# Attention phase: PSUM bank selection for score passes and side jobs, and the cross-engine ordering rules for accesses to the shared seven-bank PSUM tile

A Trainium2 kernel in Tile, reviewed for correctness before it was run.

## The reference

~~~python
import numpy as np
import jax
import jax.numpy as jnp
def _softmax(x, axis=-1):
    return jax.nn.softmax(x, axis=axis)
def _gelu(x):
    return jax.nn.gelu(x, approximate=True)
def _silu(x):
    return jax.nn.silu(x)
def _sigmoid(x):
    return jax.nn.sigmoid(x)
def _layernorm(x, axis=-1, eps=1e-05):
    m = jnp.mean(x, axis=axis, keepdims=True)
    v = jnp.var(x, axis=axis, keepdims=True)
    return (x - m) / jnp.sqrt(v + eps)
def _scatter_add(tgt, idx, src, axis=0):
    return tgt.at[idx].add(src)
def _segment_sum(src, seg, n):
    return jax.ops.segment_sum(src, seg, n)
kernel_name = 'mk_sandwich_d1_jaxref_r4_8b3aa0'
def setup_inputs(seed: int=0):
    np.random.seed(seed)
    _w = jnp.asarray
    def _L0_attn_setup():
        import jax, jax.numpy as jnp
        import numpy as np
        HEADS = 16
        def _binarize(W):
            alpha = jnp.mean(jnp.abs(W), axis=tuple(range(1, W.ndim)), keepdims=True)
            B = W + jax.lax.stop_gradient(jnp.sign(W) - W)
            return alpha * B
        def _binlinear(x, W, b):
            Wb = _binarize(W)
            return jnp.einsum('btc,oc->bto', x, Wb) + b
        key = jax.random.key(seed)
        ks = jax.random.split(key, 9)
        dim = 256
        B, T = (4, 512)
        inp = {'x': jax.random.normal(ks[0], (B, T, dim), jnp.float32), 'Wq': jax.random.normal(ks[1], (dim, dim), jnp.float32) * 0.02, 'bq': jax.random.normal(ks[2], (dim,), jnp.float32) * 0.02, 'Wk': jax.random.normal(ks[3], (dim, dim), jnp.float32) * 0.02, 'bk': jax.random.normal(ks[4], (dim,), jnp.float32) * 0.02, 'Wv': jax.random.normal(ks[5], (dim, dim), jnp.float32) * 0.02, 'bv': jax.random.normal(ks[6], (dim,), jnp.float32) * 0.02, 'Wp': jax.random.normal(ks[7], (dim, dim), jnp.float32) * 0.02, 'bp': jax.random.normal(ks[8], (dim,), jnp.float32) * 0.02}
        return inp
    _L0_attn_in = _L0_attn_setup()
    def _L0_ffn_setup():
        import jax, jax.numpy as jnp
        import numpy as np
        D_IN, D_HID = (256, 1024)
        def _ternary(key, shape):
            return jax.random.randint(key, shape, -1, 2).astype(jnp.float32)
        def _tlin(x, w, s):
            return jnp.einsum('bsi,oi->bso', x, w) * s
        key = jax.random.key(seed)
        ks = jax.random.split(key, 12)
        inv = lambda fan: 1.0 / np.sqrt(fan).astype(np.float32)
        return {'x': jax.random.normal(ks[0], (4, 512, D_IN), dtype=jnp.float32), 'w1_w': _ternary(ks[1], (D_HID, D_IN)), 'w1_s': jax.random.uniform(ks[2], (D_HID,), dtype=jnp.float32) * inv(D_IN), 'w2_w': _ternary(ks[3], (D_HID, D_IN)), 'w2_s': jax.random.uniform(ks[4], (D_HID,), dtype=jnp.float32) * inv(D_IN), 'h1_w': _ternary(ks[5], (D_HID, D_HID)), 'h1_s': jax.random.uniform(ks[6], (D_HID,), dtype=jnp.float32) * inv(D_HID), 'h2_w': _ternary(ks[7], (D_HID, D_HID)), 'h2_s': jax.random.uniform(ks[8], (D_HID,), dtype=jnp.float32) * inv(D_HID), 'w3_w': _ternary(ks[9], (D_IN, D_HID)), 'w3_s': jax.random.uniform(ks[10], (D_IN,), dtype=jnp.float32) * inv(D_HID)}
    _L0_ffn_in = _L0_ffn_setup()
    _d = {'L0_attn_x': _L0_attn_in['x'], 'L0_attn_Wq': _L0_attn_in['Wq'], 'L0_attn_bq': _L0_attn_in['bq'], 'L0_attn_Wk': _L0_attn_in['Wk'], 'L0_attn_bk': _L0_attn_in['bk'], 'L0_attn_Wv': _L0_attn_in['Wv'], 'L0_attn_bv': _L0_attn_in['bv'], 'L0_attn_Wp': _L0_attn_in['Wp'], 'L0_attn_bp': _L0_attn_in['bp'], 'L0_ffn_w1_w': _L0_ffn_in['w1_w'], 'L0_ffn_w1_s': _L0_ffn_in['w1_s'], 'L0_ffn_w2_w': _L0_ffn_in['w2_w'], 'L0_ffn_w2_s': _L0_ffn_in['w2_s'], 'L0_ffn_h1_w': _L0_ffn_in['h1_w'], 'L0_ffn_h1_s': _L0_ffn_in['h1_s'], 'L0_ffn_h2_w': _L0_ffn_in['h2_w'], 'L0_ffn_h2_s': _L0_ffn_in['h2_s'], 'L0_ffn_w3_w': _L0_ffn_in['w3_w'], 'L0_ffn_w3_s': _L0_ffn_in['w3_s']}
    _x0 = _d['L0_attn_x']
    _d['L0_attn_x'] = jax.random.normal(jax.random.fold_in(jax.random.key(seed), 1), (4, 1024, 256), dtype=_x0.dtype)
    del _x0
    return _d
def reference(L0_attn_x, L0_attn_Wq, L0_attn_bq, L0_attn_Wk, L0_attn_bk, L0_attn_Wv, L0_attn_bv, L0_attn_Wp, L0_attn_bp, L0_ffn_w1_w, L0_ffn_w1_s, L0_ffn_w2_w, L0_ffn_w2_s, L0_ffn_h1_w, L0_ffn_h1_s, L0_ffn_h2_w, L0_ffn_h2_s, L0_ffn_w3_w, L0_ffn_w3_s):
    def _L0_attn_ref(x, Wq, bq, Wk, bk, Wv, bv, Wp, bp):
        import jax, jax.numpy as jnp
        import numpy as np
        HEADS = 16
        def _binarize(W):
            alpha = jnp.mean(jnp.abs(W), axis=tuple(range(1, W.ndim)), keepdims=True)
            B = W + jax.lax.stop_gradient(jnp.sign(W) - W)
            return alpha * B
        def _binlinear(x, W, b):
            Wb = _binarize(W)
            return jnp.einsum('btc,oc->bto', x, Wb) + b
        B, T, C = x.shape
        H = HEADS
        Dh = C // H
        scale = Dh ** (-0.5)
        def split_heads(t):
            return t.reshape(B, T, H, Dh).transpose(0, 2, 1, 3)
        q = split_heads(_binlinear(x, Wq, bq))
        k = split_heads(_binlinear(x, Wk, bk))
        v = split_heads(_binlinear(x, Wv, bv))
        att = jnp.einsum('bhtd,bhsd->bhts', q, k) * scale
        att = jax.nn.softmax(att, axis=-1)
        y = jnp.einsum('bhts,bhsd->bhtd', att, v)
        y = y.transpose(0, 2, 1, 3).reshape(B, T, C)
        return _binlinear(y, Wp, bp)
    def _L0_ffn_ref(x, w1_w, w1_s, w2_w, w2_s, h1_w, h1_s, h2_w, h2_s, w3_w, w3_s):
        import jax, jax.numpy as jnp
        import numpy as np
        D_IN, D_HID = (256, 1024)
        def _ternary(key, shape):
            return jax.random.randint(key, shape, -1, 2).astype(jnp.float32)
        def _tlin(x, w, s):
            return jnp.einsum('bsi,oi->bso', x, w) * s
        h = jax.nn.silu(_tlin(x, w1_w, w1_s)) * _tlin(x, w2_w, w2_s)
        h = jax.nn.gelu(_tlin(h, h1_w, h1_s), approximate=False)
        h = jax.nn.gelu(_tlin(h, h2_w, h2_s), approximate=False)
        return _tlin(h, w3_w, w3_s)
    x = L0_attn_x
    x = x + _layernorm(_L0_attn_ref(_layernorm(x, axis=-1), L0_attn_Wq, L0_attn_bq, L0_attn_Wk, L0_attn_bk, L0_attn_Wv, L0_attn_bv, L0_attn_Wp, L0_attn_bp), axis=-1)
    x = x + _layernorm(_L0_ffn_ref(_layernorm(x, axis=-1), L0_ffn_w1_w, L0_ffn_w1_s, L0_ffn_w2_w, L0_ffn_w2_s, L0_ffn_h1_w, L0_ffn_h1_s, L0_ffn_h2_w, L0_ffn_h2_s, L0_ffn_w3_w, L0_ffn_w3_s), axis=-1)
    return x
_drawn_inputs = setup_inputs
def setup_inputs(seed=0):
    import zlib
    import numpy as np
    out = dict(_drawn_inputs(seed))
    spreads = {}
    factors = {'L0_attn_Wq': 5.113, 'L0_attn_bq': 8.0, 'L0_attn_Wk': 4.958, 'L0_attn_bk': 8.0}
    for name, (base, spread) in spreads.items():
        noise = np.random.default_rng([zlib.crc32(name.encode()), seed]).standard_normal(out[name].shape)
        drawn = base * np.exp(spread * noise) if base else spread * noise
        out[name] = jnp.asarray(drawn.astype(out[name].dtype))
    for name, factor in factors.items():
        out[name] = (out[name] * factor).astype(out[name].dtype)
    return out
~~~

## The kernel before

This version failed with a data race:

~~~text
RaceCondition: Single-core race (core 0)
READ(xnT_0_188) without proper synchronization with prior op WRITE(xnT_0_188) which is Activation instruction #12, but this READ is only synchronized with Activation instructions through #11.
Prior Instruction I-193 : ACT TensorCopy wait:S[PE_49]>=8 out=[dt.float32@xnT_0_188_set:[[2048, 128], [1, 512]]] in=[dt.float32@through_95_set+1536:[[3584, 128], [1, 512]]]  update:S[Activation_49]++1
Current Instruction I-201 :  PE Matmult wait:S[DVE_49]>=31 out=[dt.float32@through_95_set+2560:[[3584, 128], [1, 512]]] in=[dt.float32@xnT_0_188_set:[[2048, 128], [1, 512]], dt.float32@wq_sb_96_set:[[512, 128], [1, 128]]] start_tensor_calc=True stop_tensor_calc=False tile_size=(128, 128) tile_position=(0, 0)  update:S[PE_49]++1
~~~

Parts that the change does not touch are left out, as marked.

~~~python
from contextlib import ExitStack
import concourse.bass as bass
import concourse.tile as tile
from concourse import mybir
from concourse._compat import with_exitstack
from concourse.masks import make_identity
F32 = mybir.dt.float32
F32R = mybir.dt.float32r
I32 = mybir.dt.int32
AF = mybir.ActivationFunctionType
ALU = mybir.AluOpType
AX = mybir.AxisListType
PSUM = bass.MemoryType.PSUM
SYNC = mybir.DependencyInfo(mybir.DependencyClass.Sync, mybir.DependencyReason.DATA)
P = 128
HEADS = 16
EPS = 1e-5
@with_exitstack
def sandwich_kernel(
    ctx: ExitStack,
    tc: tile.TileContext,
    x: bass.AP,
# ... lines 23 to 41 left out
):
    nc = tc.nc
    B, T, C = x.shape
    F = w1T.shape[1]
    KC = C // P
    NF = F // P
    DH = C // HEADS
    NG = HEADS // 4
    NT = T // P
    NQ = T // 512
    SCALE = DH ** -0.5
    assert DH == 16 and T == 1024 and C == 256
    const = ctx.enter_context(tc.tile_pool(name="const", bufs=1))
    small = ctx.enter_context(tc.tile_pool(name="small", bufs=4))
    x_sb = const.tile([P, B, NT, C], F32, tag="x", name="x_sb")
# ... lines 57 to 60 left out
    ident = const.tile([P, P], F32, tag="ident", name="ident")
    make_identity(nc, ident)
    s1_sb = const.tile([P, NF], F32, tag="s1", name="s1_sb")
    s2_sb = const.tile([P, NF], F32, tag="s2", name="s2_sb")
    sh1_sb = const.tile([P, NF], F32, tag="sh1", name="sh1_sb")
    sh2_sb = const.tile([P, NF], F32, tag="sh2", name="sh2_sb")
    s3_bc = const.tile([P, C], F32, tag="s3", name="s3_bc")
    w1_sb = const.tile([P, KC, F], F32R, tag="w1", name="w1_sb")
    w2_sb = const.tile([P, KC, F], F32R, tag="w2", name="w2_sb")
    h1a_sb = const.tile([P, NF // 2, F], F32R, tag="h1a", name="h1a_sb")
    fxnT_sb = [
        const.tile([P, KC, 512], F32R, tag=f"fxnT{i}", name=f"fxnT{i}_sb") for i in range(2)
    ]
    flag_sb = const.tile([1, 1], I32, tag="flag", name="flag_sb")
    wp_sb = const.tile([P, KC, C], F32, tag="wp", name="wp_sb")
    bz_bc = const.tile([P, C], F32, tag="bz", name="bz_bc")
    yT_last = const.tile([P, KC, 512], F32, tag="yTl", name="yT_last")
    row_ones_t = const.tile([1, P], F32, tag="row_ones_t", name="row_ones_t")
    nc.vector.memset(row_ones_t, 1.0)
    mhalf = const.tile([P, NT], F32, tag="mhalf", name="mhalf")
    nc.gpsimd.memset(mhalf, -0.5)
    def rstd(var, n, tag):
        ve = small.tile([P, n], F32, tag=f"ve{n}", name=f"ve_{tag}")
        nc.gpsimd.tensor_scalar(ve, var, EPS, None, ALU.add)
        rs = small.tile([P, n], F32, tag=f"rsp{n}", name=f"rsp_{tag}")
        nc.gpsimd.tensor_tensor(rs, ve, mhalf[:, :n], ALU.pow)
        return rs
    def stats(zs, tag):
        n = len(zs)
        mv = small.tile([P, n, 2], F32, tag=f"mvp{n}", name=f"mvp_{tag}")
        for i, z in enumerate(zs):
            st = small.tile([P, 6], F32, tag="bnst", name=f"bnstp_{tag}_{i}")
            nc.vector.bn_stats(st, z)
            nc.vector.bn_aggr(mv[:, i, :], st)
        return mv, rstd(mv[:, :, 1], n, tag)
    with ExitStack() as actx:
        ac = actx.enter_context(tc.tile_pool(name="ac", bufs=1))
        actx.enter_context(tc.manual_schedule())
        ps = actx.enter_context(tc.tile_pool(name="ps", bufs=1, space=PSUM))
        through = ps.tile([P, 7, 512], F32, tag="through", name="through")
        taken = [0]
        written, read = ({i: [] for i in range(7)} for _ in range(2))
        def bank():
            taken[0] += 1
            return taken[0] % 7
        def state(access, engine, after):
            for other in ("PE", "ACT", "DVE"):
                if other != engine:
                    tc.declare_no_dep(
                        access.ins, group=other, keep=after, reason="another bank"
                    )
            for earlier in after:
                tc.add_manual_dep(access.ins, earlier.name, SYNC, reason="the same bank")
            tc.add_to_no_dep_group(engine, access.ins)
        def put(b, access):
            state(access, "PE", read[b])
            if read[b]:
                written[b].clear()
                read[b] = []
            written[b].append(access.ins)
        def got(banks, engine, access):
            state(access, engine, [i for b in banks for i in written[b]])
            for b in banks:
                read[b].append(access.ins)
        wq_sb = ac.tile([P, KC, C], F32, tag="wq", name="wq_sb")
        wk_sb = ac.tile([P, KC, C], F32, tag="wk", name="wk_sb")
        wv_sb = ac.tile([P, KC, C], F32, tag="wv", name="wv_sb")
        bq_sb = ac.tile([P, KC], F32, tag="bq", name="bq_sb")
        bk_sb = ac.tile([P, KC], F32, tag="bk", name="bk_sb")
        avg = ac.tile([P, P], F32, tag="avg", name="avg")
        nc.vector.memset(avg, 1.0 / C)
        row_ones = ac.tile([P, 1], F32, tag="row_ones", name="row_ones")
        nc.vector.memset(row_ones, 1.0)
        ones_r = ac.tile([P, P], F32R, tag="ones_r", name="ones_r")
        nc.vector.tensor_scalar(ones_r, ident, 0.0, 1.0, ALU.mult, ALU.add)
        negmax = ac.tile([P, 4, 4, 32], F32, tag="negmax", name="negmax")
        nc.gpsimd.memset(negmax, 0.0)
        a2 = actx.enter_context(tc.tile_pool(name="a2", bufs=2))
        a3 = actx.enter_context(tc.tile_pool(name="a3", bufs=5))
        raw_w = {}
        for name, w in (("q", wqT), ("k", wkT), ("v", wvT), ("p", wpT)):
            raw_w[name] = a3.tile([P, 2, KC, C], F32, tag="e", name=f"raw_{name}")
            nc.scalar.dma_start(raw_w[name][:, 0], w.rearrange("(k p) o -> p k o", p=P))
        bv_cols = a3.tile([P, KC + 1, P], F32, tag="e", name="bv_cols", padded_shape=[P, 8, P])
        for dst, src in ((bq_sb, bq), (bk_sb, bk), (bv_cols[:, KC, 0:KC], bv)):
            nc.scalar.dma_start(dst, src)
        nc.scalar.dma_start(bz_bc, bp.partition_broadcast(P))
        warm = ac.tile([P, 1], F32, tag="warm", name="warm")
        nc.scalar.activation(warm, row_ones, AF.Exp)
        alpha_of = {}
        def magnitudes(name):
            w, mag = raw_w[name][:, 0], raw_w[name][:, 1]
            nc.scalar.activation(mag, w, AF.Abs)
            t = alpha_of[name] = bank()
            for i in range(KC):
                put(t, nc.tensor.matmul(
                    through[:, t, :C], avg, mag[:, i, :], start=(i == 0), stop=(i == KC - 1)
                ))
        def binarize(name, dst):
            w, sgn = raw_w[name][:, 0], raw_w[name][:, 1]
            alpha = a2.tile([P, 512], F32, tag="full", name=f"alpha_{name}")
            t = alpha_of.pop(name)
            got([t], "DVE", nc.vector.tensor_copy(alpha[:, :C], through[:, t, :C]))
            nc.vector.tensor_scalar(sgn, w, 0.0, None, ALU.is_lt)
            nc.vector.scalar_tensor_tensor(sgn, w, 0.0, sgn, ALU.is_gt, ALU.subtract)
            nc.vector.tensor_sub(sgn, sgn, w)
            nc.vector.tensor_add(sgn, w, sgn)
            for i in range(KC):
                nc.vector.tensor_mul(dst[:, i, :], sgn[:, i, :], alpha[:, :C])
        def projection_bias():
            nc.vector.tensor_copy(
                bv_cols[:, 0:KC, :], bv_cols[:, KC, 0:KC].unsqueeze(2).to_broadcast([P, KC, P])
            )
            t = bank()
            for i in range(KC):
                put(t, nc.tensor.matmul(
                    through[:, t, :C], bv_cols[:, i, :], wp_sb[:, i, :],
                    start=(i == 0), stop=(i == KC - 1),
                ))
            got([t], "DVE", nc.vector.tensor_add(bz_bc, bz_bc, through[:, t, :C]))
        def load_scales():
            for dst, src in ((s1_sb, s1), (s2_sb, s2), (sh1_sb, sh1), (sh2_sb, sh2)):
                nc.sync.dma_start(dst, src)
            nc.sync.dma_start(s3_bc, s3.partition_broadcast(P))
        LEAD = 2
        STEPS = NT
        BLOCKS = B * NG * NQ
        total = BLOCKS * STEPS
        pieces_of, q_of, k_of, nmT_of, v_of, xnT_of, yT_of, nm_of, e_of, y_of = (
            {} for _ in range(10)
        )
        yn = ac.tile([P, 16, 32], F32, tag="yn", name="yn")
        nc.gpsimd.memset(yn, 1.0)
        def batch_jobs(b):
            xn_of = {}
            mv_of = {}
            def measure(half):
                tiles = range(half * NT // 2, (half + 1) * NT // 2)
                mv_of[half] = stats([x_sb[:, b, n, :] for n in tiles], f"x{b}_{half}")
            def norm(half, engine):
                mv, rs = mv_of.pop(half)
                xn = a2.tile([P, NT // 2, C], F32, tag="xn", name=f"xn_{b}_{half}")
                for i in range(NT // 2):
                    engine.tensor_scalar(
                        xn[:, i, :], x_sb[:, b, half * NT // 2 + i, :], mv[:, i, 0:1],
                        rs[:, i : i + 1], ALU.subtract, ALU.mult,
                    )
                xn_of[half] = xn
            def turn(half, k):
                if (half, k) == (0, 0):
                    xnT_of[b] = ac.tile([P, KC, T], F32, tag="xnT", name=f"xnT_{b}")
                t = bank()
                for i in range(NT // 2):
                    put(t, nc.tensor.transpose(
                        through[:, t, bass.ts(i, P)], xn_of[half][:, i, bass.ts(k, P)], ident
                    ))
                got([t], "ACT", nc.scalar.copy(
                    xnT_of[b][:, k, bass.ts(half, 512)], through[:, t, :]
                ))
            def value(m):
                if m == 0:
                    v_of[b] = a2.tile([P, NT, HEADS + 1, DH + 1], F32, tag="v", name=f"v_{b}")
                    nc.gpsimd.memset(v_of[b][:, :, :, DH], 1.0)
                    nc.gpsimd.memset(v_of[b][:, :, HEADS, 0:DH], 1.0)
                t = bank()
                for i in range(2):
                    for k in range(KC):
                        put(t, nc.tensor.matmul(
                            through[:, t, bass.ts(i, C)],
                            xnT_of[b][:, k, bass.ts(2 * m + i, P)], wv_sb[:, k, :],
                            start=(k == 0), stop=(k == KC - 1),
                        ))
                got([t], "ACT", nc.scalar.copy(
                    v_of[b][:, 2 * m : 2 * m + 2, 0:HEADS, 0:DH],
                    through[:, t, :].rearrange("p (n h d) -> p n h d", n=2, d=DH),
                ))
            if b == 0:
                return measure, norm, turn, value
            def ahead(h):
                measure(h)
                norm(h, nc.gpsimd)
            return (
                [lambda h=h: ahead(h) for h in range(2)],
                [lambda h=h, k=k: turn(h, k) for h in range(2) for k in range(KC)],
                [lambda m=m: value(m) for m in range(NT // 2)],
            )
        def group_jobs(grp):
            b, c = divmod(grp, KC)
            def part(is_q, j, engine=nc.gpsimd):
                w, tag = (wq_sb, "q") if is_q else (wk_sb, "k")
                if j == 0:
                    pieces_of[grp, is_q] = [
                        ac.tile([P, T], F32R, tag=f"{tag}{i}", name=f"{tag}{i}_{grp}")
                        for i in range(2)
                    ]
                t = bank()
                for k in range(KC):
                    put(t, nc.tensor.matmul(
                        through[:, t, :], w[:, k, bass.ts(c, P)],
                        xnT_of[b][:, k, bass.ts(j, 512)],
                        start=(k == 0), stop=(k == KC - 1),
                    ))
                full = a2.tile([P, 512], F32, tag="full", name=f"full_{grp}_{is_q}_{j}")
                got([t], "ACT", nc.scalar.activation(
                    full, through[:, t, :], AF.Identity,
                    bias=(bq_sb if is_q else bk_sb)[:, c : c + 1], scale=SCALE if is_q else 1.0,
                ))
                hi, lo = (t[:, bass.ts(j, 512)] for t in pieces_of[grp, is_q])
                engine.tensor_copy(hi, full)
                engine.tensor_sub(lo, full, hi.bitcast(F32))
            if grp == 0:
                return part
            return [lambda i=i, j=j: part(i, j) for i in (True, False) for j in range(NQ)]
        def spread(u, queues=(nc.sync,)):
            grp, i = divmod(u, 2)
            q_of[u] = [
                a2.tile([P, T], F32R, tag=f"qs{n}", name=f"qs{n}_{u}") for n in range(2)
            ]
            k_of[u] = a2.tile([P, T], F32R, tag="ks", name=f"ks_{u}")
            for g in (2, 3, 0, 1):
                rows = slice(64 * i + 16 * g, 64 * i + 16 * g + 16)
                for half in range(2):
                    to = slice(32 * g + 16 * half, 32 * g + 16 * half + 16)
                    for dst, src in (
                        (q_of[u][0], pieces_of[grp, True][0]),
                        (q_of[u][1], pieces_of[grp, True][1]),
                        (k_of[u], pieces_of[grp, False][half]),
                    ):
                        queue = queues[half % len(queues)]
                        queue.dma_start(dst[to, :].bitcast(F32), src[rows, :].bitcast(F32))
        z_of = {}
        def project_jobs(b, half):
            def project(m):
                t = bank()
                for i in range(2):
                    for k in range(KC):
                        put(t, nc.tensor.matmul(
                            through[:, t, bass.ts(i, C)],
                            yT_of[b, half][:, k, bass.ts(2 * m + i, P)], wp_sb[:, k, :],
                            start=(k == 0), stop=(k == KC - 1),
                        ))
                if m == 0:
                    z_of[b, half] = a2.tile([P, NT // 2, C], F32, tag="xn", name=f"z_{b}_{half}")
                z = z_of[b, half][:, 2 * m : 2 * m + 2, :]
                got([t], "ACT", nc.scalar.copy(
                    z, through[:, t, :].rearrange("p (n c) -> p n c", n=2)
                ))
                for i in range(2):
                    nc.gpsimd.tensor_add(z[:, i, :], z[:, i, :], bz_bc)
            def finish():
                z = z_of[b, half]
                mv, rs = stats([z[:, i, :] for i in range(NT // 2)], f"z{b}_{half}")
                for i in range(NT // 2):
# ... lines 314 to 318 left out
                    nc.gpsimd.tensor_add(x_sb[:, b, n, :], x_sb[:, b, n, :], z[:, i, :])
            return [lambda m=m: project(m) for m in range(2)] + [finish]
        def middle_input():
            st = {}
            def norm():
                tiles = [x_sb[:, 0, i, :] for i in range(4)]
                mv, rs = stats(tiles, "m0")
                st["xn"] = a2.tile([P, NT // 2, C], F32, tag="xn", name="xn_m0")
                for i, t in enumerate(tiles):
                    nc.gpsimd.tensor_scalar(
                        st["xn"][:, i, :], t, mv[:, i, 0:1], rs[:, i : i + 1],
                        ALU.subtract, ALU.mult,
                    )
            def turn(k):
                t = bank()
                for i in range(4):
                    put(t, nc.tensor.transpose(
                        through[:, t, bass.ts(i, P)], st["xn"][:, i, bass.ts(k, P)], ident
                    ))
                hi, lo = (f[:, k, :] for f in fxnT_sb)
                got([t], "ACT", nc.scalar.copy(hi, through[:, t, :]))
                got([t], "DVE", nc.vector.tensor_sub(lo, through[:, t, :], hi.bitcast(F32)))
            return norm, turn
        def first_tile(a):
            blk, i = divmod(a, STEPS)
            return blk // NQ, blk, i // 2, i % 2
        def first_pass(a, g, t, n):
            u, blk, n4, j = first_tile(a)
            qt = (blk % NQ) * 4 + n4
            rows = slice(32 * g, 32 * g + 32)
            put(t, nc.tensor.matmul(
                through[:, t, :], q_of[u][n][rows, bass.ts(qt, P)],
                k_of[u][rows, bass.ts(j, 512)], start=(n == 0), stop=(n == 1),
            ))
        def first_max(a, banks, pair):
            u, blk, n4, j = first_tile(a)
            if blk not in nm_of:
                nm_of[blk] = a2.tile([P, 4, 2, 4], F32, tag="nm", name=f"nm_{blk}")
            lo, hi = banks
            got(banks, "DVE", nc.vector.tensor_reduce(
                nm_of[blk][:, n4, j, 2 * pair : 2 * pair + 2],
                through[:, lo : hi + 1 : hi - lo, :], AX.X, ALU.max, negate=True,
            ))
        def combine(blk):
            nm = nm_of.pop(blk)
            full = small.tile([P, 4, 4], F32, tag="nmfull", name=f"nmfull_{blk}")
            nc.vector.tensor_tensor(full, nm[:, :, 0, :], nm[:, :, 1, :], ALU.min)
            high = small.tile([P, 4, 4], F32R, tag="nmhigh", name=f"nmhigh_{blk}")
            nc.vector.tensor_copy(high, full)
            nc.vector.tensor_copy(negmax[:, :, :, 0], high.bitcast(F32))
            nc.vector.tensor_sub(negmax[:, :, :, 1], full, high.bitcast(F32))
        def shift(blk):
            t = bank()
            for i in range(4):
                put(t, nc.tensor.transpose(
                    through[:, t, bass.ts(i, P)],
                    negmax[:, i, :, :].rearrange("p g j -> p (g j)"),
                    ident,
                ))
            nmT_of[blk] = a2.tile([P, 512], F32R, tag="nmT", name=f"nmT_{blk}")
            got([t], "ACT", nc.scalar.copy(nmT_of[blk], through[:, t, :]))
        def second_pass(s, g, t, n):
            blk, kt = divmod(s, STEPS)
            u, qb = divmod(blk, NQ)
            rows = slice(32 * g, 32 * g + 32)
            if n < 2:
                lhs, rhs = k_of[u][rows, bass.ts(kt, P)], q_of[u][n][rows, bass.ts(qb, 512)]
            else:
                lhs, rhs = ones_r[rows, :], nmT_of[blk][rows, :]
            put(t, nc.tensor.matmul(through[:, t, :], lhs, rhs, start=(n == 0), stop=(n == 2)))
        def attend(s, part):
            blk, n = divmod(s, STEPS)
            b, g4 = divmod(blk // NQ, NG)
            if n == 0 and part == 0:
                y_of[blk] = ps.tile([P, 512], F32, tag="y", name=f"y_{blk}")
            cols = bass.ts(part, 256)
            for g in range(4):
                nc.tensor.matmul(
                    y_of[blk][32 * g : 32 * g + 32, cols],
                    v_of[b][:, n, :, :].rearrange("p h d -> p (h d)")[
                        :, bass.ds((4 * g4 + g) * (DH + 1), 32)
                    ],
                    e_of[s][g // 2][:, g % 2, cols],
                    start=(n == 0 and part == 0), stop=(n == STEPS - 1),
                    skip_group_check=True,
                )
        yt_of = {}
        def turn_y(blk):
            yt_of[blk] = a2.tile([P, 16, 32], F32, tag="yt", name=f"yt_{blk}")
            nc.vector.transpose(yt_of[blk].rearrange("p c f -> p (c f)"), y_of.pop(blk))
        def divide(blk):
            u, qb = divmod(blk, NQ)
            b, g4 = divmod(u, NG)
            if g4 == 0:
                yT_of[b, qb] = (
                    ac.tile([P, KC, 512], F32, tag=f"yT{qb}", name=f"yT{qb}_{b}")
                    if (b, qb) != (B - 1, NQ - 1) else yT_last
                )
            yt = yt_of.pop(blk)
            r = a2.tile([P, 16], F32, tag="r", name=f"r_{blk}")
            nc.vector.reciprocal(r, yt[:, :, DH])
# ... lines 420 to 429 left out
        beside_pe = []
        def place(at, job, on_pe=False):
            jobs.setdefault(at, []).append(job)
            if on_pe:
                beside_pe.append(at)
        first = -STEPS - LEAD
        for b in range(1, B):
            norms, turns, values = batch_jobs(b)
            at = b * NG * NQ * STEPS + first
            for i, job in enumerate(norms):
                place((at - 26 + 2 * i, 0), job)
            for i, job in enumerate(turns):
                place((at - 18 + i // 2, i % 2), job, True)
            for i, job in enumerate(values):
                place((at + 4 + i // 2, i % 2), job, True)
        for u in range(1, B * NG):
            at = u * NQ * STEPS + first
            if u % 2 == 0:
                for job, when in zip(group_jobs(u // 2), (-14, -12, -10, -8)):
                    place((at + when, 1), job, True)
            place((at - 6, 0), lambda u=u: spread(u))
        for b in range(B):
            for half in range(2 if b < B - 1 else 1):
                at = (((b + 1) * NG - 1) * NQ + half + 1) * STEPS + (4, 8)[half]
                for i, job in enumerate(project_jobs(b, half)):
                    place((at + i, 1), job, i < 2)
        norm, turn = middle_input()
        place((total - 20, 0), norm)
        for k in range(KC):
            place((total - 16 + k, 1), lambda k=k, turn=turn: turn(k))
        for b in range(1, B):
            place((40 * b - 39, 0), lambda b=b: load_x(b, slice(0, NT)))
        raw_of = {}
        bits = ac.tile([P, 512], I32, tag="bits", name="bits")
        nc.gpsimd.memset(bits, 0)
        def weight_jobs():
            loads, stay, pass_by = [], [], []
            for dst, src in ((w1_sb, w1T), (w2_sb, w2T), (h1a_sb, h1T[0 : F // 2, :])):
                sv = src.rearrange("(k p) o -> p k o", p=P)
                for k in range(0, sv.shape[1], 2):
                    loads.append(
                        lambda to=dst[:, k : k + 2, :], frm=sv[:, k : k + 2, :]:
                        nc.gpsimd.dma_start(to, frm)
                    )
                for k in range(sv.shape[1]):
                    stay += [dst[:, k, bass.ts(j, 512)] for j in range(F // 512)]
            for src in (h1T[F // 2 : F, :], h2T, w3T):
                sv = src.rearrange("(k p) o -> p k o", p=P)
                width = min(512, sv.shape[2])
                n = 512 // width
                for k in range(0, sv.shape[1], n):
# ... lines 481 to 485 left out
            def load(i):
                if i < len(pass_by):
                    raw_of[i] = a2.tile([P, 512], F32, tag="wraw", name=f"wraw_{i}", bufs=1)
                    nc.sync.dma_start(
                        raw_of[i].rearrange("p (k o) -> p k o", o=pass_by[i].shape[2]), pass_by[i]
                    )
            def take(i):
                gather(raw_of.pop(i))
                load(i + 1)
            def decide():
                nc.vector.tensor_scalar(bits, bits, 0xFFF, None, ALU.bitwise_and)
                some = ac.tile([P, 1], F32, tag="some", name="some")
                nc.vector.tensor_reduce(some, bits, AX.X, ALU.max)
                nc.vector.tensor_scalar(some, some, 0.0, None, ALU.is_gt)
                t = bank()
                fl = through[0:1, t, 0:1]
                put(t, nc.tensor.matmul(fl, some, row_ones, start=True, stop=True))
                got([t], "DVE", nc.vector.tensor_copy(flag_sb, fl))
            return loads, (
                [lambda w=w: gather(w) for w in stay[:-1]]
                + [lambda: (gather(stay[-1]), load(0))]
                + [lambda i=i: take(i) for i in range(len(pass_by))]
                + [decide]
            )
        loads, gathers = weight_jobs()
        for i, job in enumerate(loads):
            place((34 + 2 * i, 0), job)
        at = 44
        for job in gathers:
            at, slot = min((k for k in beside_pe if at + 3 <= k[0] <= at + 5), default=(at + 4, 1))
            place((at, slot), job)
        def run_jobs(s, slot):
            for job in jobs.pop((s, slot), ()):
                job()
        measure, norm, turn, value = batch_jobs(0)
        part = group_jobs(0)
        magnitudes("q")
        magnitudes("k")
        nc.vector.tensor_scalar(bq_sb, bq_sb, SCALE, None, ALU.mult)
        measure(0)
        measure(1)
        norm(0, nc.vector)
        binarize("q", wq_sb)
        for k in range(KC):
            turn(0, k)
        part(True, 0)
        norm(1, nc.vector)
        for k in range(KC):
            turn(1, k)
        binarize("k", wk_sb)
        part(True, 1, nc.vector)
        part(False, 0, nc.vector)
        part(False, 1, nc.vector)
        magnitudes("v")
        spread(0, (nc.sync, nc.scalar))
        binarize("v", wv_sb)
        place((first, 0), lambda: magnitudes("p"))
        place((first + 1, 0), lambda: binarize("p", wp_sb))
        place((first + 2, 0), projection_bias)
        for m in range(NT // 2):
            place((first + 3 + m, 0), lambda m=m: value(m))
        place((4, 0), load_scales)
        for s in range(first, total + 2):
            a = s - first
            second = 0 <= s < total
            if second:
                e_of[s] = []
            for half in range(2):
                second_of, first_of = [], []
                if second:
                    e_of[s].append(a3.tile([P, 2, 512], F32, tag="e", name=f"e_{s}_{half}"))
                    second_of = [(g, bank()) for g in (2 * half, 2 * half + 1)]
                if a < total:
                    banks = [bank() for _ in range(2)]
                    late = banks[1]
                    banks.sort()
                    first_of = [(2 * (1 - half) + i, t, t == late) for i, t in enumerate(banks)]
                    first_of.sort(key=lambda f: f[2])
                for n in range(3):
                    for g, t in second_of[:1]:
                        second_pass(s, g, t, n)
                    for g, t, begin in first_of:
                        if 0 <= n - begin < 2:
                            first_pass(a, g, t, n - begin)
                    for g, t in second_of[1:]:
                        second_pass(s, g, t, n)
                for g, t in second_of:
                    got([t], "ACT", nc.scalar.activation(
                        e_of[s][half][:, g % 2, :], through[:, t, :], AF.Exp
                    ))
                if a < total:
                    first_max(a, banks, 1 - half)
                if 0 <= s - 1 < total:
                    attend(s - 1, half)
                if half == 0 and s > STEPS and s % STEPS == 1:
                    divide(s // STEPS - 1)
                run_jobs(s, half)
            if a < total and a % STEPS == STEPS - 1:
                combine(a // STEPS)
            if a >= STEPS and a % STEPS == 0 and a // STEPS - 1 < BLOCKS:
                shift(a // STEPS - 1)
            if s >= STEPS and s % STEPS == 0:
                turn_y(s // STEPS - 1)
        for at in sorted(jobs):
# ... lines 590 to 592 left out
    def mlp(tag, low_too):
        with ExitStack() as fctx:
            def pool(name, bufs, **space):
                return fctx.enter_context(
                    tc.tile_pool(name=name + tag, bufs=bufs, reuse_waits="tile", **space)
# ... lines 598 to 605 left out
            h1b_sb = fw.tile([P, NF // 2, F], F32R, tag="h1b", name="h1b_sb" + tag)
            h2_sb = fw.tile([P, NF, F], F32R, tag="h2", name="h2_sb" + tag)
            w3_sb = fw.tile([P, NF, C], F32R, tag="w3", name="w3_sb" + tag)
# ... lines 609 to 611 left out
            def rows(w, k):
                n = w[0].shape[1]
                return w[k // n][:, k % n, :]
            def half_k(name, dtype=F32):
                return f2.tile([P, 512], dtype, tag="t", name=name, bufs=4)
            def pair_c(name):
                return f2.tile([P, 2, C], F32, tag="z", name=name)
            def fetch(raw, wT, ks, cols):
# ... lines 620 to 623 left out
                )
                return raw[:, :n, :]
            for dst, wT, parts in (
                (h1b_sb, h1T[F // 2 : F, :], 2), (h2_sb, h2T, 4), (w3_sb, w3T, 1)
            ):
                n = dst.shape[1] // parts
                for i in range(parts):
                    ks = bass.ts(i, n)
                    nc.gpsimd.dma_start(
                        dst[:, ks, :], wT.rearrange("(k p) o -> p k o", p=P)[:, ks, :]
                    )
            if low_too:
# ... lines 636 to 639 left out
            def low_piece(w, wT, ks, cols, name):
                raw = fetch(half_k("raw_" + name), wT, ks, cols)
                lo = half_k("low_" + name, F32R).rearrange(
                    "p (k o) -> p k o", o=cols.stop - cols.start
                )[:, : ks.stop - ks.start, :]
                for k in range(ks.start, ks.stop):
                    i = k - ks.start
                    nc.vector.tensor_sub(
                        lo[:, i, :], raw[:, i, :], rows(w, k)[:, cols].bitcast(F32)
                    )
                return lo
            def split(hi, lo, full):
                nc.vector.tensor_copy(hi, full)
                nc.vector.tensor_sub(lo, full, hi.bitcast(F32))
            def pieces(name):
                return [
                    f2.tile([P, NF, 512], F32R, tag=f"h{i}", name=f"{name}_{i}") for i in range(2)
                ]
            def tokens(blk, i):
                b, j = divmod(blk, per_batch)
                return x_sb[:, b, 4 * j + i, :]
            def products(w, wT, src, cs, name, done):
                n_k = len(w) * w[0].shape[1]
                out = {}
                def run(c, ks):
                    if c not in out:
                        out[c] = ps_f.tile([P, 512], F32, tag="f", name=f"{name}_{c}")
                    cols = slice(P * c, P * c + P)
                    lo = None
                    for k in ks:
                        if low_too and k % 4 == 0:
                            lo = low_piece(
                                w, wT, slice(k, min(k + 4, n_k)), cols, f"{name}_{c}_{k}"
                            )
                        ws = [rows(w, k)[:, cols]] + ([lo[:, k % 4, :]] if low_too else [])
                        for i, wk in enumerate(ws):
                            for j in range(2):
                                nc.tensor.matmul(
                                    out[c], wk, src[j][:, k, :],
                                    start=(k == 0 and i == 0 and j == 0),
                                    stop=(k == n_k - 1 and i == len(ws) - 1 and j == 1),
                                )
                head = cs[:3] if n_k > 2 and not low_too else []
                for c in head:
                    run(c, range(n_k - 2))
                for c in cs:
                    run(c, range(n_k - 2, n_k) if c in head else range(n_k))
                    done(c, out.pop(c))
            xn_of, xnT_of_blk = {}, {}
            warm2 = f2.tile([P, 1], F32, tag="warm", name="warm" + tag, bufs=1)
# ... lines 690 to 697 left out
            def turn(blk):
                xnT = fxnT_sb
                for k in range(KC):
                    tr = ps_o.tile([P, 512], F32, tag="o", name=f"ftr{tag}_{blk}_{k}")
# ... lines 702 to 718 left out
            def gated(blk):
# ... lines 720 to 726 left out
                def pieces_behind():
                    c, g = products_of.pop(0)
                    split_act(h[0][:, c, :], h[1][:, c, :], g)
                def split_act(hi, lo, full):
                    nc.scalar.copy(hi, full)
                    rests.append((hi, lo, full))
                rests = []
                def up(c, ps):
# ... lines 735 to 739 left out
                    rest()
                def rest():
                    for hi, lo, full in rests:
                        nc.vector.tensor_sub(lo, full, hi.bitcast(F32))
# ... lines 744 to 753 left out
            def down(blk, g2):
# ... lines 755 to 757 left out
                def run(i, ks):
                    if i not in out_ps:
                        out_ps[i] = ps_o.tile([P, 512], F32, tag="o", name=f"fzp{tag}_{blk}_{i}")
# ... lines 761 to 811 left out
            def last_projection():
                zps = []
                for m in range(2):
                    zp = ps_o.tile([P, 512], F32, tag="o", name=f"zp{tag}_{m}")
# ... lines 816 to 855 left out
def kernel(**inputs):
# ... lines 857 to 879 left out
    for i, v in enumerate(ins):
        name = f"in_{i}_dram"
        arrays[name] = np.ascontiguousarray(v)
        args.append(
            nc.dram_tensor(name, v.shape, mybir.dt.from_np(v.dtype), kind="ExternalInput").ap()
        )
    args.append(
        nc.dram_tensor("out_dram", att["x"].shape, F32, kind="ExternalOutput").ap()
# ... lines 888 to 893 left out
~~~

## The change

The attention phase keeps seven PSUM banks in one tile, `through`, and replaces automatic cross-bank dependencies with explicit same-bank ones. This version keeps the real data dependencies of matmuls whose operands ScalarE writes (`xnT`, `nmT`), through `operands` lists and a `for_pe` flag. It also orders every reader of a bank after that bank's earlier readers. The round-robin bank counter becomes a small look-ahead search that picks the least recently used banks and gives each first-pass pair two adjacent banks, so one contiguous reduce covers both.

~~~diff
--- before.py
+++ after.py
@@ -97,32 +97,62 @@
         ac = actx.enter_context(tc.tile_pool(name="ac", bufs=1))
         actx.enter_context(tc.manual_schedule())
         ps = actx.enter_context(tc.tile_pool(name="ps", bufs=1, space=PSUM))
         through = ps.tile([P, 7, 512], F32, tag="through", name="through")
-        taken = [0]
+        banks = list(range(7))
         written, read = ({i: [] for i in range(7)} for _ in range(2))
-        def bank():
-            taken[0] += 1
-            return taken[0] % 7
-        def state(access, engine, after):
-            for other in ("PE", "ACT", "DVE"):
-                if other != engine:
-                    tc.declare_no_dep(
-                        access.ins, group=other, keep=after, reason="another bank"
-                    )
+        def halves(order, seconds, firsts, depth):
+            best = None
+            for k in range(seconds + firsts, 8):
+                some = order[:k]
+                for lo in [i for i in some if i + 1 in some] if firsts else [None]:
+                    pair = [lo, lo + 1] if firsts else []
+                    rest = [i for i in some if i not in pair][:seconds]
+                    for two in (rest, rest[::-1]):
+                        late = max((order.index(i) for i in pair), default=0)
+                        cost = 10 * (k - seconds - firsts) + (late < k - 1)
+                        new = [i for i in order if i not in two + pair]
+                        new += two[:1] + pair + two[1:]
+                        if depth and (best is None or cost < best[0]):
+                            cost += halves(new, seconds, firsts, depth - 1)[0]
+                        if best is None or cost < best[0]:
+                            best = cost, two, pair, new
+                if best:
+                    return best
+        def take(seconds, firsts):
+            _, two, pair, new = halves(banks, seconds, firsts, 3 if seconds and firsts else 0)
+            pair = sorted(pair, key=banks.index)
+            banks[:] = new
+            return two, pair
+        def bank(between=True):
+            def then(b):
+                rest = [i for i in banks if i != b]
+                return rest[:3] + [b] + rest[3:] if between else rest + [b]
+            some = banks[:3] if between else banks[:1]
+            b = min(some, key=lambda b: halves(then(b), 2, 2, 2)[0])
+            banks[:] = then(b)
+            return b
+        def state(access, engine, after, others, operands=()):
+            for other in others:
+                tc.declare_no_dep(
+                    access.ins, group=other, keep=[*after, *operands], reason="another bank"
+                )
             for earlier in after:
                 tc.add_manual_dep(access.ins, earlier.name, SYNC, reason="the same bank")
             tc.add_to_no_dep_group(engine, access.ins)
-        def put(b, access):
-            state(access, "PE", read[b])
+            return access.ins
+        def put(b, access, operands=()):
+            state(access, "PE", read[b], ("ACT", "DVE"), operands)
             if read[b]:
                 written[b].clear()
                 read[b] = []
             written[b].append(access.ins)
-        def got(banks, engine, access):
-            state(access, engine, [i for b in banks for i in written[b]])
+        def got(banks, engine, access, for_pe=False):
+            others = [o for o in ("PE", "ACT", "DVE") if o != engine and not (for_pe and o == "PE")]
+            after = [i for b in banks for i in written[b] + read[b]]
             for b in banks:
                 read[b].append(access.ins)
+            return state(access, engine, after, others)
         wq_sb = ac.tile([P, KC, C], F32, tag="wq", name="wq_sb")
         wk_sb = ac.tile([P, KC, C], F32, tag="wk", name="wk_sb")
         wv_sb = ac.tile([P, KC, C], F32, tag="wv", name="wv_sb")
         bq_sb = ac.tile([P, KC], F32, tag="bq", name="bq_sb")
@@ -150,18 +180,21 @@
         alpha_of = {}
         def magnitudes(name):
             w, mag = raw_w[name][:, 0], raw_w[name][:, 1]
             nc.scalar.activation(mag, w, AF.Abs)
-            t = alpha_of[name] = bank()
+            t = alpha_of[name] = bank(False)
             for i in range(KC):
                 put(t, nc.tensor.matmul(
                     through[:, t, :C], avg, mag[:, i, :], start=(i == 0), stop=(i == KC - 1)
                 ))
-        def binarize(name, dst):
-            w, sgn = raw_w[name][:, 0], raw_w[name][:, 1]
+        def mean(name):
             alpha = a2.tile([P, 512], F32, tag="full", name=f"alpha_{name}")
             t = alpha_of.pop(name)
             got([t], "DVE", nc.vector.tensor_copy(alpha[:, :C], through[:, t, :C]))
+            return alpha
+        def binarize(name, dst):
+            w, sgn = raw_w[name][:, 0], raw_w[name][:, 1]
+            alpha = alpha_of.pop(name) if name == "p" else mean(name)
             nc.vector.tensor_scalar(sgn, w, 0.0, None, ALU.is_lt)
             nc.vector.scalar_tensor_tensor(sgn, w, 0.0, sgn, ALU.is_gt, ALU.subtract)
             nc.vector.tensor_sub(sgn, sgn, w)
             nc.vector.tensor_add(sgn, w, sgn)
@@ -188,8 +221,9 @@
         total = BLOCKS * STEPS
         pieces_of, q_of, k_of, nmT_of, v_of, xnT_of, yT_of, nm_of, e_of, y_of = (
             {} for _ in range(10)
         )
+        xnT_by, nmT_by = {b: [] for b in range(B)}, {}
         yn = ac.tile([P, 16, 32], F32, tag="yn", name="yn")
         nc.gpsimd.memset(yn, 1.0)
         def batch_jobs(b):
             xn_of = {}
@@ -208,16 +242,16 @@
                 xn_of[half] = xn
             def turn(half, k):
                 if (half, k) == (0, 0):
                     xnT_of[b] = ac.tile([P, KC, T], F32, tag="xnT", name=f"xnT_{b}")
-                t = bank()
+                t = bank(b > 0)
                 for i in range(NT // 2):
                     put(t, nc.tensor.transpose(
                         through[:, t, bass.ts(i, P)], xn_of[half][:, i, bass.ts(k, P)], ident
                     ))
-                got([t], "ACT", nc.scalar.copy(
+                xnT_by[b].append(got([t], "ACT", nc.scalar.copy(
                     xnT_of[b][:, k, bass.ts(half, 512)], through[:, t, :]
-                ))
+                ), for_pe=True))
             def value(m):
                 if m == 0:
                     v_of[b] = a2.tile([P, NT, HEADS + 1, DH + 1], F32, tag="v", name=f"v_{b}")
                     nc.gpsimd.memset(v_of[b][:, :, :, DH], 1.0)
@@ -228,9 +262,9 @@
                         put(t, nc.tensor.matmul(
                             through[:, t, bass.ts(i, C)],
                             xnT_of[b][:, k, bass.ts(2 * m + i, P)], wv_sb[:, k, :],
                             start=(k == 0), stop=(k == KC - 1),
-                        ))
+                        ), xnT_by[b])
                 got([t], "ACT", nc.scalar.copy(
                     v_of[b][:, 2 * m : 2 * m + 2, 0:HEADS, 0:DH],
                     through[:, t, :].rearrange("p (n h d) -> p n h d", n=2, d=DH),
                 ))
@@ -252,15 +286,15 @@
                     pieces_of[grp, is_q] = [
                         ac.tile([P, T], F32R, tag=f"{tag}{i}", name=f"{tag}{i}_{grp}")
                         for i in range(2)
                     ]
-                t = bank()
+                t = bank(grp > 0)
                 for k in range(KC):
                     put(t, nc.tensor.matmul(
                         through[:, t, :], w[:, k, bass.ts(c, P)],
                         xnT_of[b][:, k, bass.ts(j, 512)],
                         start=(k == 0), stop=(k == KC - 1),
-                    ))
+                    ), xnT_by[b])
                 full = a2.tile([P, 512], F32, tag="full", name=f"full_{grp}_{is_q}_{j}")
                 got([t], "ACT", nc.scalar.activation(
                     full, through[:, t, :], AF.Identity,
                     bias=(bq_sb if is_q else bk_sb)[:, c : c + 1], scale=SCALE if is_q else 1.0,
@@ -353,12 +387,11 @@
         def first_max(a, banks, pair):
             u, blk, n4, j = first_tile(a)
             if blk not in nm_of:
                 nm_of[blk] = a2.tile([P, 4, 2, 4], F32, tag="nm", name=f"nm_{blk}")
-            lo, hi = banks
             got(banks, "DVE", nc.vector.tensor_reduce(
                 nm_of[blk][:, n4, j, 2 * pair : 2 * pair + 2],
-                through[:, lo : hi + 1 : hi - lo, :], AX.X, ALU.max, negate=True,
+                through[:, min(banks) : max(banks) + 1, :], AX.X, ALU.max, negate=True,
             ))
         def combine(blk):
             nm = nm_of.pop(blk)
             full = small.tile([P, 4, 4], F32, tag="nmfull", name=f"nmfull_{blk}")
@@ -375,18 +408,23 @@
                     negmax[:, i, :, :].rearrange("p g j -> p (g j)"),
                     ident,
                 ))
             nmT_of[blk] = a2.tile([P, 512], F32R, tag="nmT", name=f"nmT_{blk}")
-            got([t], "ACT", nc.scalar.copy(nmT_of[blk], through[:, t, :]))
+            nmT_by[blk] = got(
+                [t], "ACT", nc.scalar.copy(nmT_of[blk], through[:, t, :]), for_pe=True
+            )
         def second_pass(s, g, t, n):
             blk, kt = divmod(s, STEPS)
             u, qb = divmod(blk, NQ)
             rows = slice(32 * g, 32 * g + 32)
             if n < 2:
                 lhs, rhs = k_of[u][rows, bass.ts(kt, P)], q_of[u][n][rows, bass.ts(qb, 512)]
             else:
                 lhs, rhs = ones_r[rows, :], nmT_of[blk][rows, :]
-            put(t, nc.tensor.matmul(through[:, t, :], lhs, rhs, start=(n == 0), stop=(n == 2)))
+            put(
+                t, nc.tensor.matmul(through[:, t, :], lhs, rhs, start=(n == 0), stop=(n == 2)),
+                [nmT_by[blk]] if n == 2 else [],
+            )
         def attend(s, part):
             blk, n = divmod(s, STEPS)
             b, g4 = divmod(blk // NQ, NG)
             if n == 0 and part == 0:
@@ -538,9 +576,9 @@
         part(False, 1, nc.vector)
         magnitudes("v")
         spread(0, (nc.sync, nc.scalar))
         binarize("v", wv_sb)
-        place((first, 0), lambda: magnitudes("p"))
+        place((first, 0), lambda: (magnitudes("p"), alpha_of.update(p=mean("p"))))
         place((first + 1, 0), lambda: binarize("p", wp_sb))
         place((first + 2, 0), projection_bias)
         for m in range(NT // 2):
             place((first + 3 + m, 0), lambda m=m: value(m))
@@ -553,15 +591,15 @@
             for half in range(2):
                 second_of, first_of = [], []
                 if second:
                     e_of[s].append(a3.tile([P, 2, 512], F32, tag="e", name=f"e_{s}_{half}"))
-                    second_of = [(g, bank()) for g in (2 * half, 2 * half + 1)]
+                two, pair = take(2 * second, 2 * (a < total))
+                if second:
+                    second_of = list(zip((2 * half, 2 * half + 1), two))
                 if a < total:
-                    banks = [bank() for _ in range(2)]
-                    late = banks[1]
-                    banks.sort()
-                    first_of = [(2 * (1 - half) + i, t, t == late) for i, t in enumerate(banks)]
-                    first_of.sort(key=lambda f: f[2])
+                    first_of = [
+                        (2 * (1 - half) + t - min(pair), t, begin) for begin, t in enumerate(pair)
+                    ]
                 for n in range(3):
                     for g, t in second_of[:1]:
                         second_pass(s, g, t, n)
                     for g, t, begin in first_of:
@@ -573,9 +611,9 @@
                     got([t], "ACT", nc.scalar.activation(
                         e_of[s][half][:, g % 2, :], through[:, t, :], AF.Exp
                     ))
                 if a < total:
-                    first_max(a, banks, 1 - half)
+                    first_max(a, pair, 1 - half)
                 if 0 <= s - 1 < total:
                     attend(s - 1, half)
                 if half == 0 and s > STEPS and s % STEPS == 1:
                     divide(s // STEPS - 1)
~~~

## The check

The check is the build for the chip, then a run in the instruction-level simulator with its race detector on. The run must end, and the outputs must be finite and agree with the reference within bounds. The ways it can end:

A. it passes
B. a data race: two accesses to the same memory (SBUF, PSUM or DRAM) that nothing orders, a PSUM bank conflict among them
C. a semaphore race: a wait that different increments can meet, or an increment or clear that is not ordered with a wait and can change what the wait sees
D. deadlock or hang: instructions wait on each other for ever, whether the build finds the cycle, the simulator stops, or the run times out
E. NaN or inf turns up in an output or on the way
F. wrong values: finite, but they differ from the reference by more than the check allows
G. a read of memory that was never written or still holds another tile's data, or an access out of bounds
H. the build refuses the kernel: no space, an operand or instruction that the hardware rules do not allow, or a check of the builder such as low-precision accumulation
I. the chip stops the program with an error

## The review, before the run

**Dropped dependencies (highest risk).** `state` drops the edges between an access and other engines' groups, except those in `keep`. Any SBUF tile written by a `got` and read by a `put` therefore needs an exemption. Outputs of each `got`:
- `xnT` is read by `part` and `value`. Both now pass `xnT_by[b]`, and the copy uses `for_pe=True`, so neither end drops the edge. For `part(True, 0)` the list holds the two half-0 copies, which is all it reads. For b > 0 the turns sit at 64b-28 and 64b-27, and the first part at 64b-24, so the list is complete.
- `nmT` is read by `second_pass` with n == 2, which passes `[nmT_by[blk]]`. The copy is `for_pe`.
- `e_of` and `v_of` are read by `attend`, which is not a `put` and belongs to no group, so its edges survive.
- `full`, `z`, `alpha`, `bz_bc`, `nm_of` and `flag_sb` feed ungrouped GpSimd or VectorE work or later code.
- `fxnT` hi is written on ACT and read by the DVE `tensor_sub`. `after` now includes `read[b]`, so that subtraction has a manual dependency on the ACT copy. This also separates the two engines' reads of one bank, which the PSUM page of the Trainium skill counts as a collision even for read against read.

**Slot reuse under dropped edges.**
- `z` takes an `xn` slot whose last readers may be grouped PE transposes. Its copy waits for project matmuls issued later on PE. The TensorE page of the Trainium skill says matmuls complete in program order, so that wait covers the older reads.
- The `e` slots once held `raw_*` and `bv_cols`. The binarize reads are ungrouped, and the magnitude and bias matmuls precede the second-pass matmuls each Exp waits for.
- `full` alternates between alpha and ACT tiles. Every previous holder's readers are ungrouped DVE or GpSimd work.

**Banks.** `put` makes the first write after a read wait on every entry of `read[b]`; later writes inherit that in PE order. `got` waits on all of `written[b]`. Reinserting a bank at index 3 shortens its reuse distance but cannot skip these waits.

A bank must not be reallocated before its reader is emitted:
- Start-up uses `bank(False)`: q takes 0, k 1, turns 2 and 3, part 4, turns 5 and 6. q is read before bank 0 returns, and k (`binarize("k", wk_sb)`) before `part(False, 0)` takes bank 1.
- v is read before the loop starts.
- p is now read in the same job through `mean("p")`; its alpha survives until `first + 1`, with no other `full` tile between.
- All other jobs put and read within one call.

**Search.** With (2,2), k = 5 of seven banks always contains an adjacent pair, so `halves` never returns None. With (0,2), k reaches 7. (2,0) and (0,0) give an empty `pair`, and the default of `max` handles it. `new` is always a permutation. `two` and `pair` are disjoint. At most a few thousand evaluations per call is affordable.

**Indices.** `2 * (1 - half) + t - min(pair)` maps the lower bank to the even group, which matches the reduce output `2 * pair : 2 * pair + 2`. The slice `min(banks) : max(banks) + 1` covers exactly two banks. Each first-pass bank gets n - begin = 0 and 1, so one start and one stop.

**Deadlock.** Added edges point backwards in trace order. `e` needs at most five live tiles, as before.

**Names.** The `take` inside `weight_jobs` is local. The loop no longer rebinds `banks`.

**Numerics and initialisation.** Arithmetic, dtypes and tile shapes are unchanged. Only the bank numbers move.

**Least trust:** `keep=[*after, *operands]`. For `xnT` and `nmT` it is what preserves the edge at the matmul's end, because `state` adds no manual dependency for `operands`. The previous run stopped early, so later bank reuse and the omitted body of `divide` are also unproven.

A 0.68, B 0.16, C 0.01, D 0.03, E 0.01, F 0.04, G 0.03, H 0.03, I 0.01.
Forecast: A.

## The result

The version passed the check. It also gave the right result on a Trainium2 chip.

## Why

**Operand edges into the matmuls.** The earlier run decides what mattered most here. It reported PE instruction I-201 reading `xnT_0_188` after Activation I-193 wrote it, ordered only through Activation #11 while the write was #12.

The offsets place both. In the old counter, `magnitudes("q")` and `magnitudes("k")` take banks 1 and 2, the two turns take 3 and 4, and `part(True, 0)` takes 5. I-193 reads `through` at +1536, bank 3, and I-201 writes at +2560, bank 5. So the first matmul of `part(True, 0)` did not wait for the copy of `turn(0, 0)`.

The old `state` dropped a PE access's edges to the whole ACT group except the entries of `after`. For a `put`, `after` was `read[b]`, the readers of the destination bank. The writer of an operand is not among them.

Now `keep=[*after, *operands]` receives `xnT_by[b]` in `part` and `value`. The copy is made with `for_pe=True`, so it no longer declares PE edges away either. `xnT` lives in `ac` with `bufs=1`, and a later batch's copy must wait for the earlier batch's matmuls. Those matmuls precede, in PE order, the transposes which the copy waits for.

**The shift operand.** `second_pass` with n == 2 reads `nmT_of[blk]`, also written by ACT, and passes `[nmT_by[blk]]`. `shift(0)` is emitted when a = 8, at s = -2. The second pass of block 0 starts at s = 0, and no Exp that reads `through` has been emitted before that. Without the operand, only a bank-reuse wait could have ordered the two. That variant is not run.

**Two readers of one bank.** In the `turn` of `middle_input`, ACT copies the bank to `hi`, and then DVE subtracts `hi` from the same bank. The old `got` kept only `written[b]`, so the DVE access lost both its order after the ACT read and its edge on `hi`. The new `after` takes `written[b] + read[b]`, which restores both. The earlier run stopped long before this place.

**Bank reuse.** `put` waits on every entry of `read[b]` at the first write, and PE order carries the later writes. `got` waits on every entry of `written[b]`. The choice of bank is therefore free, provided no bank is handed out while its reader has yet to be emitted; in that case `read[b]` would be empty and the write would wait for no reader of the bank.

At start-up `bank(False)` walks 0 to 6. Bank 0 is read in `binarize("q", wq_sb)` before `part(True, 1)` takes it again. Bank 1 is read in `binarize("k", wk_sb)` before `part(False, 0)`. For p, `alpha_of.update(p=mean("p"))` reads the bank in the same job, so the loop's search cannot take it in between.

**First-pass pairs.** The two banks are adjacent, so `through[:, min(banks) : max(banks) + 1, :]` covers exactly them. `2 * (1 - half) + t - min(pair)` gives the lower bank the even group, as the reduce output expects. Numbering the groups by issue order instead would swap two maxima whenever the higher bank goes first.

**Not settled.** No run removes one piece of the change alone. That the `xnT` edge was missing is shown by a tool. That the `nmT` edge, `for_pe` and `read[b]` in `after` each keep an edge which the old code dropped is read from the code; whether each is needed is not shown, as a bank-reuse wait or PE order can cover such a pair. The result says nothing of whether the bank search gains time.

## On a chip

The simulator ran one modelled timing, with a race detector that judges by the waits, while the PSUM page of the Trainium skill says that two engines on one bank and quadrant at once raise an error and can return wrong data, near the edge of the overlap even without the error. Here a Trainium2 run also gave the right result, which supports the bank waits; that every other timing is safe rests on the edges in the code and on the detector's silence, not on runs of those timings.

## The review in hindsight

The forecast was right. The deciding step was the rule "Any SBUF tile written by a `got` and read by a `put` therefore needs an exemption", followed by a list of the outputs of the `got` calls (all but the `lo` half of `fxnT`) and their readers. This is the class of edge that the earlier race report had shown missing, and the list went past the reported tile to `nmT` and to the `hi` read in `middle_input`.

The bank part was also closed with numbers: the start-up sequence 0 to 6, and p read in its own job.

One gap is real. The section on slot reuse covers `z`, `e` and `full` but not `xnT`, which has a single slot, nor `nmT` with two. There an ACT write must wait for grouped PE reads of an older tile. PE order answers it: those reads precede the transposes which the copy waits for. The statement about the cost of the search was an estimate without a count.

## What to carry to other kernels

When a kernel removes automatic dependencies by engine group, list every tile that one group writes and another reads, not only the buffer the removal was meant for: the earlier run raced on an SBUF operand while the hand-written edges spoke only of PSUM banks. Give each such operand its own kept edge, and check the reverse direction where the slot is used again. When one reported race is fixed, look for the same pattern later in the code, since the run stopped at the first.
